# Re-planned split of the B·u tiles between Pool and DVE with paired Pool instructions, and a four-quadrant layout for the B/C projection and its staging buffer

A Trainium2 kernel in raw Bass, reviewed for correctness before it was run.

## The reference

~~~python
import numpy as np
import jax
import jax.numpy as jnp
def _softmax(x, axis=-1):
    return jax.nn.softmax(x, axis=axis)
def _gelu(x):
    return jax.nn.gelu(x, approximate=True)
def _silu(x):
    return jax.nn.silu(x)
def _sigmoid(x):
    return jax.nn.sigmoid(x)
def _layernorm(x, axis=-1, eps=1e-05):
    m = jnp.mean(x, axis=axis, keepdims=True)
    v = jnp.var(x, axis=axis, keepdims=True)
    return (x - m) / jnp.sqrt(v + eps)
def _scatter_add(tgt, idx, src, axis=0):
    return tgt.at[idx].add(src)
def _segment_sum(src, seg, n):
    return jax.ops.segment_sum(src, seg, n)
kernel_name = 'mk_seq_preln_d1_jaxref_r4_bf00db'
def setup_inputs(seed: int=0):
    np.random.seed(seed)
    _w = jnp.asarray
    def _L0_attn_setup():
        import jax, jax.numpy as jnp
        import numpy as np
        D_MODEL = 256
        EXPAND = 2
        D_INNER = EXPAND * D_MODEL
        D_STATE = 16
        D_CONV = 4
        DT_RANK = D_INNER
        BATCH, SEQ = (2, 256)
        EPS = 1e-05
        def _rmsnorm(x, w):
            var = jnp.mean(jnp.square(x), axis=-1, keepdims=True)
            return x * jax.lax.rsqrt(var + EPS) * w
        def _forward(x, rms_w, W_in, conv_w, conv_b, W_x, W_dt, A_log, W_out):
            B, L, _ = x.shape
            residual = x
            xn = _rmsnorm(x, rms_w)
            xr = xn @ W_in
            xs, res = jnp.split(xr, 2, axis=-1)
            xc = jnp.transpose(xs, (0, 2, 1))
            xc = jnp.pad(xc, ((0, 0), (0, 0), (D_CONV - 1, 0)))
            xc = jax.lax.conv_general_dilated(xc, conv_w, window_strides=(1,), padding='VALID', dimension_numbers=('NCH', 'OIH', 'NCH'), feature_group_count=D_INNER)
            xc = xc + conv_b[None, :, None]
            xs = jax.nn.silu(jnp.transpose(xc, (0, 2, 1)))
            x_ssm = xs @ W_x
            dt, Bm, Cm = jnp.split(x_ssm, [D_INNER, D_INNER + D_STATE], axis=-1)
            dt = jax.nn.softplus(dt @ W_dt)
            A = -jnp.exp(A_log)
            A_disc = jnp.exp(A[None, None] * dt[..., None])
            Bx = dt[..., None] * Bm[:, :, None, :] * xs[..., None]
            def step(h, inp):
                Ad_t, Bx_t, C_t = inp
                h = Ad_t * h + Bx_t
                y = jnp.einsum('bdn,bn->bd', h, C_t)
                return (h, y)
            h0 = jnp.zeros((B, D_INNER, D_STATE), xs.dtype)
            _, ys = jax.lax.scan(step, h0, (jnp.transpose(A_disc, (1, 0, 2, 3)), jnp.transpose(Bx, (1, 0, 2, 3)), jnp.transpose(Cm, (1, 0, 2))))
            y = jnp.transpose(ys, (1, 0, 2))
            y = y * jax.nn.silu(res)
            out = y @ W_out
            return residual + out
        key = jax.random.key(seed)
        ks = jax.random.split(key, 9)
        s = 0.02
        return {'x': jax.random.normal(ks[0], (BATCH, SEQ, D_MODEL), jnp.float32), 'rms_w': jnp.ones((D_MODEL,), jnp.float32), 'W_in': jax.random.normal(ks[1], (D_MODEL, 2 * D_INNER), jnp.float32) * s, 'conv_w': jax.random.normal(ks[2], (D_INNER, 1, D_CONV), jnp.float32) * 0.2, 'conv_b': jax.random.normal(ks[3], (D_INNER,), jnp.float32) * 0.02, 'W_x': jax.random.normal(ks[4], (D_INNER, DT_RANK + 2 * D_STATE), jnp.float32) * s, 'W_dt': jax.random.normal(ks[5], (DT_RANK, D_INNER), jnp.float32) * s, 'A_log': jax.random.normal(ks[6], (D_INNER, D_STATE), jnp.float32), 'W_out': jax.random.normal(ks[7], (D_INNER, D_MODEL), jnp.float32) * s}
    _L0_attn_in = _L0_attn_setup()
    def _L0_ffn_setup():
        import jax, jax.numpy as jnp
        import numpy as np
        D_MODEL = 256
        D_FF = 704
        N_EXPERTS = 8
        key = jax.random.key(seed)
        k_in, k1, k2, k3 = jax.random.split(key, 4)
        scale = 0.02
        inputs = jax.random.normal(k_in, (4, N_EXPERTS * 512, D_MODEL), dtype=jnp.float32)
        w1 = jax.random.normal(k1, (N_EXPERTS, D_MODEL, D_FF), dtype=jnp.float32) * scale
        w3 = jax.random.normal(k3, (N_EXPERTS, D_MODEL, D_FF), dtype=jnp.float32) * scale
        w2 = jax.random.normal(k2, (N_EXPERTS, D_FF, D_MODEL), dtype=jnp.float32) * scale
        return {'inputs': inputs, 'w1': w1, 'w3': w3, 'w2': w2}
    _L0_ffn_in = _L0_ffn_setup()
    _d = {'L0_attn_x': _L0_attn_in['x'], 'L0_attn_rms_w': _L0_attn_in['rms_w'], 'L0_attn_W_in': _L0_attn_in['W_in'], 'L0_attn_conv_w': _L0_attn_in['conv_w'], 'L0_attn_conv_b': _L0_attn_in['conv_b'], 'L0_attn_W_x': _L0_attn_in['W_x'], 'L0_attn_W_dt': _L0_attn_in['W_dt'], 'L0_attn_A_log': _L0_attn_in['A_log'], 'L0_attn_W_out': _L0_attn_in['W_out'], 'L0_ffn_w1': _L0_ffn_in['w1'], 'L0_ffn_w3': _L0_ffn_in['w3'], 'L0_ffn_w2': _L0_ffn_in['w2']}
    _x0 = _d['L0_attn_x']
    _d['L0_attn_x'] = jax.random.normal(jax.random.fold_in(jax.random.key(seed), 1), (1, 4096, 256), dtype=_x0.dtype)
    del _x0
    return _d
def reference(L0_attn_x, L0_attn_rms_w, L0_attn_W_in, L0_attn_conv_w, L0_attn_conv_b, L0_attn_W_x, L0_attn_W_dt, L0_attn_A_log, L0_attn_W_out, L0_ffn_w1, L0_ffn_w3, L0_ffn_w2):
    def _L0_attn_ref(x, rms_w, W_in, conv_w, conv_b, W_x, W_dt, A_log, W_out):
        import jax, jax.numpy as jnp
        import numpy as np
        D_MODEL = 256
        EXPAND = 2
        D_INNER = EXPAND * D_MODEL
        D_STATE = 16
        D_CONV = 4
        DT_RANK = D_INNER
        BATCH, SEQ = (2, 256)
        EPS = 1e-05
        def _rmsnorm(x, w):
            var = jnp.mean(jnp.square(x), axis=-1, keepdims=True)
            return x * jax.lax.rsqrt(var + EPS) * w
        def _forward(x, rms_w, W_in, conv_w, conv_b, W_x, W_dt, A_log, W_out):
            B, L, _ = x.shape
            residual = x
            xn = _rmsnorm(x, rms_w)
            xr = xn @ W_in
            xs, res = jnp.split(xr, 2, axis=-1)
            xc = jnp.transpose(xs, (0, 2, 1))
            xc = jnp.pad(xc, ((0, 0), (0, 0), (D_CONV - 1, 0)))
            xc = jax.lax.conv_general_dilated(xc, conv_w, window_strides=(1,), padding='VALID', dimension_numbers=('NCH', 'OIH', 'NCH'), feature_group_count=D_INNER)
            xc = xc + conv_b[None, :, None]
            xs = jax.nn.silu(jnp.transpose(xc, (0, 2, 1)))
            x_ssm = xs @ W_x
            dt, Bm, Cm = jnp.split(x_ssm, [D_INNER, D_INNER + D_STATE], axis=-1)
            dt = jax.nn.softplus(dt @ W_dt)
            A = -jnp.exp(A_log)
            A_disc = jnp.exp(A[None, None] * dt[..., None])
            Bx = dt[..., None] * Bm[:, :, None, :] * xs[..., None]
            def step(h, inp):
                Ad_t, Bx_t, C_t = inp
                h = Ad_t * h + Bx_t
                y = jnp.einsum('bdn,bn->bd', h, C_t)
                return (h, y)
            h0 = jnp.zeros((B, D_INNER, D_STATE), xs.dtype)
            _, ys = jax.lax.scan(step, h0, (jnp.transpose(A_disc, (1, 0, 2, 3)), jnp.transpose(Bx, (1, 0, 2, 3)), jnp.transpose(Cm, (1, 0, 2))))
            y = jnp.transpose(ys, (1, 0, 2))
            y = y * jax.nn.silu(res)
            out = y @ W_out
            return residual + out
        return _forward(x, rms_w, W_in, conv_w, conv_b, W_x, W_dt, A_log, W_out)
    def _L0_ffn_ref(inputs, w1, w3, w2):
        import jax, jax.numpy as jnp
        import numpy as np
        D_MODEL = 256
        D_FF = 704
        N_EXPERTS = 8
        B, T, D = inputs.shape
        E = w1.shape[0]
        C = T // E
        x = inputs.reshape(B, E, C, D)
        gate = jnp.einsum('becd,edf->becf', x, w1)
        up = jnp.einsum('becd,edf->becf', x, w3)
        h = jax.nn.silu(gate) * up
        out = jnp.einsum('becf,efd->becd', h, w2)
        return out.reshape(B, T, D)
    x = L0_attn_x
    x = x + _L0_attn_ref(_layernorm(x, axis=-1), L0_attn_rms_w, L0_attn_W_in, L0_attn_conv_w, L0_attn_conv_b, L0_attn_W_x, L0_attn_W_dt, L0_attn_A_log, L0_attn_W_out)
    x = x + _L0_ffn_ref(_layernorm(x, axis=-1), L0_ffn_w1, L0_ffn_w3, L0_ffn_w2)
    return x
_drawn_inputs = setup_inputs
def setup_inputs(seed=0):
    import zlib
    import numpy as np
    out = dict(_drawn_inputs(seed))
    spreads = {'L0_attn_rms_w': (1.0, 0.2)}
    factors = {}
    for name, (base, spread) in spreads.items():
        noise = np.random.default_rng([zlib.crc32(name.encode()), seed]).standard_normal(out[name].shape)
        drawn = base * np.exp(spread * noise) if base else spread * noise
        out[name] = jnp.asarray(drawn.astype(out[name].dtype))
    for name, factor in factors.items():
        out[name] = (out[name] * factor).astype(out[name].dtype)
    return out
~~~

## The kernel before

This version passed the check below.

Parts that the change does not touch are left out, as marked.

~~~python
import concourse.bass as bass
from concourse import mybir
from contextlib import ExitStack
f32 = mybir.dt.float32
bf16 = mybir.dt.bfloat16
ALU = mybir.AluOpType
ACT = mybir.ActivationFunctionType
def mamba_moe_layer(nc, x, rms_w, W_in, conv_w, conv_b, W_x, W_dt, A_log, W_out, w1, w3, w2, out):
    T, D = x.shape[1], x.shape[2]
    DI, N = A_log.shape
    TAPS = conv_w.shape[2]
    E, _, FF = w1.shape
    P = 128
    TC = T // E
    NT = TC // P
    KD = D // P
    ND = DI // P
    HALO = TAPS - 1
    NG = 2
    GPD = N // NG
    Q = ND * GPD
    NS = Q * NG
    RING = 4
    HC = 4
    LAG = 3
    AHEAD = 3
    SG = 4
    SQ = SG // NG
    POOL_BU = (1, 4, 7, 10, 11, 14, 17, 18, 21, 22, 23, 24, 27, 29)
    DVE_BU = tuple(q for q in range(Q) if q not in POOL_BU)
    POOL_BU_0 = (1, 2, 6, 8, 12, 13, 18, 19, 22, 23, 28, 30)
    DVE_BU_0 = tuple(q for q in range(Q) if q not in POOL_BU_0)
    POOL_BU_E = (1, 4, 7, 8, 10, 11, 14, 16, 19, 20, 21, 23, 25, 26, 29)
    DVE_BU_E = tuple(q for q in range(Q) if q not in POOL_BU_E)
    QH = Q // 2
    HF = TC // 2
    SN = 2 * NG
    LAG_E = 2
    SWITCH = 24
    FT = FF // P
    FR = FF - FT * P
    W = 2 * N
    assert FR * 2 == P and Q % RING == 0 and Q % HC == 0 and TC == 512 and GPD * NG == N and N % SG == 0
    EPS = 1e-5
    ctx = ExitStack()
    with ctx:
        def sb(name, shape, dt=f32):
            return ctx.enter_context(nc.sbuf_tensor(name, shape, dt))
        def pb(name):
            return ctx.enter_context(nc.psum_tensor(name, [P, TC], f32))
        def sem(name):
            return ctx.enter_context(nc.semaphore(name))
# ... lines 53 to 56 left out
        dt_ = sb("dt_", [P, ND, TC])
        xs = sb("xs", [P, ND, TC])
        u = sb("u", [P, ND, TC])
        yt = sb("yt", [P, TC])
        sres = [sb(f"sres{b}", [P, ND, TC]) for b in range(2)]
        xin = sb("xin", [P, NT, D])
        xT = sb("xT", [P, KD, TC])
        xpre = sb("xpre", [P, ND, HALO + TC])
        hb = sb("hb", [P, FT + 1, TC])
        x1 = sb("x1", [P, NT, D])
        xn2 = xin
        bc_s = hb[0:W, FT, :]
        w_a = sb("w_a", [P, KD * 2 * DI])
        wbc = sb("wbc", [P, ND, W])
        wout = sb("wout", [P, ND, D])
        cdiag = sb("cdiag", [P, ND, TAPS - 1, P])
        w13 = sb("w13", [P, KD, 2, FT * P])
        w13t = sb("w13t", [P, KD, P])
        w2s = sb("w2s", [P, FT + 1, D])
        ident = sb("ident", [P, P])
        a_neg = sb("a_neg", [P, ND, N])
        cw = sb("cw", [P, ND, TAPS])
        cb = sb("cb", [P, ND])
        rw = sb("rw", [P, KD])
        state = sb("state", [P, Q, NG])
# ... lines 82 to 91 left out
        wc_kept = nc.dram_tensor("wc_kept", [P, ND * DI], f32, kind="Internal")
        bc_kept = nc.dram_tensor("bc_kept", [W, TC], f32, kind="Internal")
# ... lines 94 to 101 left out
        NB = len(gbank)
        PLAN = [
# ... lines 104 to 114 left out
        SETUP = [
# ... lines 116 to 119 left out
        FIRST = [
# ... lines 121 to 129 left out
        FINAL = [
# ... lines 131 to 138 left out
        LAST = [
# ... lines 140 to 143 left out
        BANKS = {"XT": KD, "OXT": KD}
        WHOLE = ("IN", "CV", "RES", "DT", "GATE", "UP", "TAIL", "YT", "XT", "OXT", "M", "DOWN", "OXH")
# ... lines 146 to 175 left out
        free = [sem(f"free{b}") for b in range(NB)]
        def has_front(i):
            return -1 <= i < E - 1
        def has_scan(i):
# ... lines 180 to 196 left out
        def wait_dt(e, c, d):
            wait_read(e, c - 1, "DT", d)
        def filled(ins, i, name, k):
            ins.then_inc(full[PLACE[i, name, k][0]], 1)
        def read_out(ins, i, name, k):
            ins.then_inc(free[PLACE[i, name, k][0]], 1)
        class Event:
# ... lines 204 to 246 left out
        def before(tiles, q):
            return sum(t < q for t in tiles)
        def pool_bu(c):
            return POOL_BU_0 if c == 0 else POOL_BU_E if c == E - 1 else POOL_BU
        def dve_bu(c):
            return DVE_BU_0 if c == 0 else DVE_BU_E if c == E - 1 else DVE_BU
        def wait_bu(e, c, q):
            if q in pool_bu(c):
                bup_ok.wait(e, c, before(pool_bu(c), q) + 1)
            else:
                bud_ok.wait(e, c, before(dve_bu(c), q) + 1)
        def wait_all_bu(e, c, q):
            bup_ok.wait(e, c, before(pool_bu(c), q))
            bud_ok.wait(e, c, before(dve_bu(c), q))
        def halved(c, q):
            return c == E - 1 and q >= QH
        def spot(c, q):
            if halved(c, q):
                m = q - QH
                return ND // 2 + m // (N // SN) % 2, m % (N // SN) * SN, SN, slice(m // GPD * HF, (m // GPD + 1) * HF)
            return q // GPD, q % GPD * NG, NG, slice(0, TC)
        def scans(c, q):
            return NG * q if not halved(c, q) else NG * QH + SN * (q - QH)
        def tile_of(buf, c, q):
            tile = buf[:, q % RING, :, :]
            return tile.rearrange("p a t -> p (a t)").rearrange("p (n t) -> p n t", n=SN) if halved(c, q) else tile
        def e_of(c, j):
            if c < E - 1 or j < NG * QH:
                return ebank[j % 2][:, :]
            return ebank[j // 2 % 2][:, j % 2 * HF:(j % 2 + 1) * HF]
        def tile_before(c, q, by):
            return (c, q - by) if q >= by else (c - 1, q - by + Q)
        s_small, s_wx_in, s_wdt_in, s_wout_in = sem("s_small"), sem("s_wx_in"), sem("s_wdt_in"), sem("s_wout_in")
# ... lines 280 to 301 left out
        POOL_CONSTS = 10
        spare = (ubank, ybank, *ebank)
        FED = 2
        block = ctx.enter_context(nc.Block())
        def rows(t, c):
            return t[0, bass.ds(c * TC, TC), :].rearrange("(b p) d -> p b d", p=P)
        def run(table, table0, final, last, group, always=False):
            for i in range(E + 1):
                on = {"next": (has_next(i), i + 2, i), "front": (has_front(i), i + 1, i),
# ... lines 311 to 319 left out
        def _(e):
# ... lines 321 to 340 left out
            def load_b(c, g):
                wait_all_bu(e, c - 1, Q - GPD + SQ * (g + 1))
                bc_out.wait(e, c)
                e.dma_start(b_all[:, SG * g:SG * (g + 1), :], bc_kept[SG * g:SG * (g + 1), :].unsqueeze(0).broadcast_to([P, SG, TC])
                            ).then_inc(b_in[g].sem, 16)
            def load_c(c, g):
                ch_ok.wait(e, c - 1, Q - GPD + SQ * (g + 1))
                e.dma_start(c_all[:, SG * g:SG * (g + 1), :], bc_kept[N + SG * g:N + SG * (g + 1), :].unsqueeze(0).broadcast_to([P, SG, TC])
                            ).then_inc(c_in[g].sem, 16)
            wait_read(e, -1, "BC", 0)
            e.dma_start(bc_kept[:, :], bc_s).then_inc(bc_out.sem, 16)
            load_b(0, 1)
            load_c(0, 0)
# ... lines 354 to 358 left out
            load_c(0, 3)
            b_in[0].wait(e, 0)
            wait_read(e, -1, "WC", 2)
            e.dma_start(wc_kept[:, :], wc_first.rearrange("p a b -> p (a b)")).then_inc(s_wk, 16)
# ... lines 363 to 366 left out
            def iteration(i):
# ... lines 368 to 373 left out
                    wait_full(e, i, "RES", ND - 1)
                    e.wait_ge(s_wk, 16)
                    e.dma_start(w_a[:, :], wc_kept[:, :]).then_inc(wc_in.sem, 16)
                if has_next(i) and i > 0:
                    wait_full(e, i - 1, "XT", KD - 1)
                    wait_full(e, i, "OXT", KD - 1)
                    load_x(i + 2)
                if has_front(i):
                    wait_read(e, i, "BC", 0)
                    for g in range(N // SG):
                        b_in[g].wait(e, i)
                        c_in[g].wait(e, i)
                    e.dma_start(bc_kept[:, :], bc_s).then_inc(bc_out.sem, 16)
                if has_back(i) and i < E:
                    if i == E - 1:
                        wait_full(e, i, "OXT", KD - 1)
                        load_x1(i)
                    wait_full(e, i, "UP", FT - 1)
                    load_w13(i)
                if has_front(i):
                    load_b(i + 1, 0)
                    load_c(i + 1, 0)
                    load_b(i + 1, 1)
                if has_next(i):
                    wait_full(e, i, "DT", ND - 1)
# ... lines 399 to 420 left out
        def _(e):
# ... lines 422 to 438 left out
            def front(c, i):
                roots.wait(e, c, 4)
                xn_ok.wait(e, c - 1)
                x1a_ok.wait(e, c - 3)
                mine = st[:, c % 3, :, :]
                scales.by(e.tensor_tensor(mine[:, 3:7:3, :], mine[:, 4:8:3, :], mine[:, 2, :].unsqueeze(1).broadcast_to([P, 2, NT]), ALU.mult))
            def u_of(d):
                def job(c, i):
                    wait_dt(e, c, d)
                    xs_ok.wait(e, c)
                    ub_ok.wait(e, c - 1, d + 1)
                    u_ok.by(e.tensor_tensor(u[:, d, :], dt_[:, d, :], xs[:, d, :], ALU.mult))
                return job
            def bu(c, q):
                d, n, many, tok = spot(c, q)
                u_ok.wait(e, c, d + 1)
                if d == 0 or (c, d) == (0, 1):
                    b_in[n // SG].wait(e, c)
                if c == 0 and before(POOL_BU_0, q) == before(POOL_BU_0, FED):
                    bup_ok.wait(e, 0, before(POOL_BU_0, FED))
                cb, qb = tile_before(c, q, RING)
                ch_ok.wait(e, cb, qb + 1)
                st_ok.wait(e, cb, qb // 2 + 1)
                bup_ok.by(e.tensor_tensor(tile_of(ring, c, q), b_all[:, n:n + many, tok],
                                          u[:, d, tok].unsqueeze(1).broadcast_to([P, many, tok.stop - tok.start]), ALU.mult))
            def group(c, q):
                d, n, many, tok = spot(c, q)
                if (c, q) == (E - 1, Q - 1):
                    many = many // 2
                h_ok.wait(e, c, scans(c, q) + many)
                if q < GPD:
                    c_in[n // SG].wait(e, c)
                y_ok.wait(e, c, q + 1 - HC)
                ch_ok.by(e.tensor_tensor(tile_of(hc, c, q)[:, 0:many, :], tile_of(ring, c, q)[:, 0:many, :], c_all[:, n:n + many, tok], ALU.mult))
                r = q + AHEAD
                if r < Q and r in pool_bu(c):
                    bu(c, r)
                elif r >= Q and has_scan(c + 1) and r - Q in pool_bu(c + 1):
                    bu(c + 1, r - Q)
            def back(c, i):
                roots2.wait(e, c)
                xn2_ok.wait(e, c - 1)
                scales2.by(e.tensor_tensor(st2[:, 3, :], st2[:, 2, :], st2[:, 1, :], ALU.mult))
            front(0, -2)
            front(1, -1)
            for q in range(FED, AHEAD):
                if q in POOL_BU_0:
                    bu(0, q)
            table = [(4, "scan", u_of(ND - 1)), (10, "back", back), (21, "next", front), (24, "front", u_of(0)),
                     (27, "front", u_of(1)), (29, "front", u_of(2))]
            table0 = [(3, "late", u_of(1)), (7, "late", u_of(2)), (10, "late", u_of(3)), (23, "next", front),
                      (27, "front", u_of(0)), (28, "front", u_of(1)), (29, "front", u_of(2))]
            run(table, table0, [(4, "scan", u_of(ND - 1))], [], group)
        @block.vector
        def _(e):
            def taps():
                for d in range(ND):
                    for k in range(TAPS - 1):
                        e.tensor_scalar(cdiag[:, d, k, :], ident[:, :], cw[:, d, k:k + 1], None, ALU.mult).then_inc(s_cd, 1)
            def normal_first():
                scales.wait(e, 0)
                for b in range(NT // 2, NT):
                    xn_ok.by(e.tensor_scalar(xin[:, b, :], xin[:, b, :], st[:, 0, 4, b:b + 1], st[:, 0, 3, b:b + 1], ALU.mult, ALU.add))
            def turned_first():
                e.wait_ge(s_rwl, 16)
                bank = wait_full(e, -2, "XT", 1)
                read_out(e.tensor_scalar(xT[:, 1, :], bank[:, :], rw[:, 1:2], None, ALU.mult), -2, "XT", 1)
            def weights_x():
                e.wait_ge(s_wx_in, 16)
                e.tensor_copy(wbc[:, :, :], wx_ld[:, :, DI:DI + W]).then_inc(s_wb, 1)
                for j in range(ND - 1):
                    if j == 2:
# ... lines 511 to 531 left out
            def feed(q, n):
                u_ok.wait(e, 0, 1)
                bank = wait_full(e, -1, "SEL", q * NG + n)
                read_out(e.tensor_tensor(ring[:, q, n, :], bank[:, :], u[:, 0, :], ALU.mult), -1, "SEL", q * NG + n)
            def fed(c, i):
# ... lines 537 to 541 left out
            def take():
                return e.tensor_copy(taken[:, :], ident[0:1, 0:1])
            def row_stats(c, src, tmp, dst, first, second):
                for b in range(NT):
                    last = e.bn_stats(tmp[:, b, :], src[:, b, :])
# ... lines 547 to 557 left out
            def dt_of(d):
                def job(c, i):
                    soft.wait(e, c, 3 * (d + 1))
                    e_ok.wait(e, c - 1, GPD * NG * (d + 1))
                    u_ok.wait(e, c - 1, d + 1)
                    bank = wait_full(e, i, "DT", d)
                    read_out(e.scalar_tensor_tensor(dt_[:, d, :], bank[:, :], 0.0, xpre[:, d, HALO:HALO + TC], ALU.max, ALU.add), i, "DT", d)
                return job
            def bu(c, q):
                d, n, many, tok = spot(c, q)
                ub_ok.wait(e, c, (ND // 2 + tok.start // HF if halved(c, q) else d) + 1)
                if d == 0 or (c, d) == (0, 1):
                    b_in[n // SG].wait(e, c)
                cb, qb = tile_before(c, q, RING)
                ch_ok.wait(e, cb, qb + 1)
                st_ok.wait(e, cb, qb // 2 + 1)
                ub = ubank[:, (d - ND // 2) * HF:(d - ND // 2 + 1) * HF] if halved(c, q) else ubank[:, :]
                bud_ok.by(e.tensor_tensor(tile_of(ring, c, q), b_all[:, n:n + many, tok],
                                          ub.unsqueeze(1).broadcast_to([P, many, tok.stop - tok.start]), ALU.mult))
            def group(c, q):
                if c > 0 or q >= FED:
                    wait_bu(e, c, q)
                d, n0, many, tok = spot(c, q)
                if tok.start == 0:
                    st_ok.wait(e, c - 1, (d * N + n0) // (2 * NG) + 1)
                else:
                    st_ok.wait(e, c, (q - GPD) // 2 + 1)
                for n in range(many):
                    j = scans(c, q) + n
                    if c == 0 and q == 0:
                        feed(q, n)
                    if c == 0 and q < FED:
                        wait_read(e, -1, "SEL", j)
                    e_ok.wait(e, c, j + 2 - j % 2 if halved(c, q) else j + 1)
                    row = tile_of(ring, c, q)[:, n, :]
                    first = d * N + n0 + n
                    h_ok.by(e.tensor_tensor_scan(row, e_of(c, j), row, initial=all_states[:, first:first + 1],
                                                 op0=ALU.mult, op1=ALU.add))
                if (c, q) == (E - 1, QH):
                    bu(c, q + 1)
                    bu(c, q + 2)
                elif q + 1 < Q and q + 1 in dve_bu(c) and (c, q) != (E - 1, QH + 1):
                    bu(c, q + 1)
                elif q + 1 == Q and has_scan(c + 1):
                    bu(c + 1, 0)
            def gated(d):
                def job(c, i):
                    bank = wait_full(e, i, "YT", d)
                    sr_ok.wait(e, c)
                    mine = sres[c % 2][:, d, :]
                    read_out(e.tensor_tensor(mine, bank[:, :], mine, ALU.mult), i, "YT", d)
                return job
            def m_stats(c, i):
                stats2.wait(e, c - 1)
# ... lines 612 to 621 left out
            def last_c(c, i):
                q = Q - 1
                d, n, many, tok = spot(c, q)
                h_ok.wait(e, c, scans(c, q) + many)
                y_ok.wait(e, c, q + 1 - HC)
                e.tensor_tensor(tile_of(hc, c, q)[:, NG:, :], tile_of(ring, c, q)[:, NG:, :], c_all[:, n + NG:n + many, tok], ALU.mult).then_inc(s_hc, 1)
            def gated_half(g):
                def job(c, i):
# ... lines 630 to 646 left out
            def ahead_hidden(c, i):
                e.wait_ge(s_si, 2)
                wait_read(e, i, "GT", 2)
                tail = hb[FR:P, FT, 0:HF]
                e.tensor_tensor(tail, tail, staged_tail, ALU.mult).then_inc(s_hd, 1)
                wait_read(e, i, "UH", 0)
                e.tensor_tensor(hb[:, 0:2, 0:HF], hb[:, 0:2, 0:HF], staged, ALU.mult).then_inc(s_hd, 1)
            def up_half(i, k, f, many, h):
                bank, mine = wait_full(e, i, "UH", k), hb[:, f:f + many, h * HF:(h + 1) * HF]
                read_out(e.tensor_tensor(mine, mine, bank[:, 0:many * HF].rearrange("p (f t) -> p f t", f=many), ALU.mult), i, "UH", k)
            def normal_last(c, i):
                e.wait_ge(s_rth[1], 3)
                e.tensor_tensor(st2[:, 3, 2:4], st2[:, 2, 2:4], st2[:, 1, 2:4], ALU.mult).then_inc(s_sch[1], 1)
                stored.wait(e, c - 1)
                e.wait_ge(s_sch[1], 1)
                bank = gbank[PLACE[i, "M", 1][0]]
                for b in range(2, NT):
                    e.tensor_scalar(normed(c)[:, b, :], bank[:, (b - 2) * D:(b - 1) * D], st2[:, 1, b:b + 1], st2[:, 3, b:b + 1],
                                    ALU.mult, ALU.add).then_inc(s_xnh[1], 1)
            def turned_last(c, i):
                bank = wait_full(e, i, "OXH", 1)
# ... lines 668 to 672 left out
            def finish(c, i):
# ... lines 674 to 684 left out
                add_rows(i, 3)
            def hidden(f):
                def job(c, i):
                    silu_ok.wait(e, c, 2)
                    bank = wait_full(e, i, "UP", f)
                    read_out(e.tensor_tensor(hb[:, f, :], hb[:, f, :], bank[:, :], ALU.mult), i, "UP", f)
                return job
            def hidden_tail(c, i):
                silu_ok.wait(e, c, 3)
                bank = wait_full(e, i, "TAIL", 0)
                read_out(e.tensor_tensor(hb[FR:P, FT, :], hb[FR:P, FT, :], bank[FR:P, :], ALU.mult), i, "TAIL", 0)
            e.wait_ge(s_id, POOL_CONSTS)
            x_stats(0, -2)
            normal_first()
            weights_x()
            e.wait_ge(s_cw_in, 16)
            for d in range(ND):
                convolve_first(d)
            x_stats(1, -1)
            taps()
            dt_of(0)(0, -1)
            first_u()
            table = [(4, "back", gated(ND - 1)), (8, "back", m_stats), (12, "scan", gated(0)), (17, "front", dt_of(0)),
                     (19, "next", x_stats), (19, "scan", gated(1)), (20, "back", hidden(0)), (20, "back", hidden(1)),
                     (20, "back", hidden_tail), (21, "back", hidden(2)), (22, "back", hidden(3)), (23, "back", hidden(4)),
                     (26, "front", dt_of(1)), (27, "front", dt_of(2)), (30, "scan", gated(2)),
                     (30, "front", dt_of(ND - 1))]
            table0 = [(0, "late", fed), (4, "late", dt_of(1)), (5, "late", dt_of(2)), (9, "late", dt_of(3)),
                      (19, "next", x_stats), (19, "scan", gated(0)), (23, "scan", gated(1)), (27, "front", dt_of(0)),
                      (27, "front", dt_of(1)), (29, "front", dt_of(2)), (30, "scan", gated(2)), (30, "front", dt_of(ND - 1))]
            final = [(4, "back", gated(ND - 1)), (7, "back", m_stats), (12, "scan", gated(0)), (16, "back", hidden(0)),
                     (16, "back", hidden(1)), (16, "back", hidden_tail), (17, "back", hidden(2)), (17, "back", hidden(3)),
                     (18, "back", hidden(4)), (19, "scan", gated(1)), (24, "ahead", gated_half(0)), (25, "ahead", gated_half(1)),
                     (26, "ahead", stats_half(0)), (30, "ahead", gated_half(2))]
            last = [(1, "back", last_c), (1, "back", ahead_hidden), (1, "back", gated_half(3)), (2, "back", lambda c, i: up_half(i, 1, 2, 2, 0)),
                    (2, "back", lambda c, i: up_half(i, 2, 4, 1, 0)),
                    (2, "back", stats_half(1)), (6, "back", normal_last), (6, "back", turned_last), (7, "back", finish)]
            run(table, table0, final, last, group)
        @block.scalar
        def _(e):
            LOG_EXP = "natural_log_exp_and_others"
            e.dma_start(rw[:, :], rms_w.rearrange("(d p) -> p d", p=P), allow_slow_non_contiguous=True).then_inc(s_rwl, 16)
            e.dma_start(cw[:, :, :], conv_w.rearrange("(d p) a k -> p d (a k)", p=P)).then_inc(s_cw_in, 16)
            e.dma_start(cb[:, :], conv_b.rearrange("(d p) -> p d", p=P), allow_slow_non_contiguous=True).then_inc(s_small, 16)
            e.dma_start(a_neg[:, :, :], A_log.rearrange("(d p) n -> p d n", p=P)).then_inc(s_small, 16)
            e.preload_act_table_set(LOG_EXP)
            e.wait_ge(s_id, POOL_CONSTS)
            def group(c, q):
                d, n0, many, tok = spot(c, q)
                wait_dt(e, c, d)
                for n in range(many):
                    j = scans(c, q) + n
                    h_ok.wait(e, c, j - 1 if not halved(c, q) or j == NG * QH else j - j % 2 - 2)
                    e_ok.by(e.activation(e_of(c, j), dt_[:, d, tok], ACT.Exp, scale=a_neg[:, d, n0 + n:n0 + n + 1]))
                if q % 2 == 0 and (q > 0 or c > 0):
                    cs, qs = tile_before(c, q, 2)
                    h_ok.wait(e, cs, scans(cs, qs) + 2 * spot(cs, qs)[2])
                    if halved(cs, qs):
                        ds, ns, _, _ = spot(cs, qs)
# ... lines 744 to 754 left out
            def u_half(c, h):
                u_ok.wait(e, c, ND)
                bud_ok.wait(e, c, before(dve_bu(c), QH + h * GPD))
                ub_ok.by(e.activation(ubank[:, :].rearrange("p (d t) -> p d t", d=ND // 2), u[:, ND // 2:ND, h * HF:(h + 1) * HF], ACT.Copy))
            def u_bank(c, d):
                u_ok.wait(e, c, d + 1)
                bud_ok.wait(e, c, before(dve_bu(c), d * GPD))
                ub_ok.by(e.activation(ubank[:, :], u[:, d, :], ACT.Copy))
            def move(name, k, i, dst, scale=1.0, src=lambda bank: bank[:, :]):
                bank = wait_full(e, i, name, k)
                read_out(e.activation(dst, src(bank), ACT.Copy, scale=scale), i, name, k)
# ... lines 766 to 785 left out
            def turned(name):
# ... lines 787 to 789 left out
                return job
            def before_conv(*ds):
                def job(c, i):
                    for d in ds:
# ... lines 794 to 798 left out
                return job
            def convolved(d):
                def job(c, i):
                    u_ok.wait(e, c - 1, d + 1)
                    move("CV", d, i, xs[:, d, :])
                return job
# ... lines 805 to 823 left out
                e.preload_act_table(ACT.Silu)
                xs_silus(c, i)
                if i == 1:
                    res_silu(c - 1, i - 1)
                e.preload_act_table_set(LOG_EXP)
            def silus_first(c, i):
                halo(c, i)
                e.preload_act_table(ACT.Silu)
                xs_silus(c, i)
                res_silu(c - 1, i - 1)
                e.preload_act_table_set(LOG_EXP)
            def bc_read(c, i):
                bc_out.wait(e, c - 1)
                bank = wait_full(e, i, "BC", 0)
                read_out(e.activation(bc_s, bank[0:W, :], ACT.Copy), i, "BC", 0)
            def y_read(d):
                def job(c, i):
                    y_ok.wait(e, c, GPD * (d + 1))
                    if d > 0:
                        wait_full(e, c, "YT", d - 1)
                    elif c > 0:
                        wait_full(e, c, "YT", ND - 1)
                    yv_ok.by(e.activation(yt[:, :], ybank[:, :], ACT.Copy))
                return job
            def softplus(d):
                def job(c, i):
                    raw, part = wait_full(e, i, "DT", d), xpre[:, d, HALO:HALO + TC]
                    soft.by(e.activation(part, raw[:, :], ACT.Abs))
                    soft.wait(e, c, 3 * d + 1)
                    soft.by(e.activation(part, part, ACT.Exp, scale=-1.0))
                    soft.wait(e, c, 3 * d + 2)
# ... lines 855 to 861 left out
            def wc_rest(h):
# ... lines 863 to 865 left out
                return job
            def residual(*ts):
                def job(c, i):
                    x1_in.wait(e, c)
# ... lines 870 to 879 left out
            def y_half(g):
                def job(c, i):
                    y_ok.wait(e, c, QH + N // SN * (g + 1))
                    if g < 2:
                        wait_full(e, c, "YT", 1)
                    else:
                        wait_full(e, i, "YH", g - 2)
# ... lines 887 to 902 left out
            def rooted_half(h):
                two, done = slice(2 * h, 2 * h + 2), s_rth[h]
                e.wait_ge(s_sth[h], 1)
                e.activation(st2[:, 0, two], mv2[:, two, 1], ACT.Ln, bias=consts[:, 0, 0:1]).then_inc(done, 1)
                e.activation(st2[:, 2, two], mv2[:, two, 0], ACT.Copy, scale=-1.0).then_inc(done, 1)
                e.wait_ge(done, 1)
                e.activation(st2[:, 1, two], st2[:, 0, two], ACT.Exp, scale=-0.5).then_inc(done, 1)
# ... lines 910 to 913 left out
            def ahead_normal(c, i):
                rooted_half(0)
                e.wait_ge(s_rth[0], 3)
                for b in range(2):
                    e.activation(st2[:, 3, b:b + 1], st2[:, 2, b:b + 1], ACT.Copy, scale=st2[:, 1, b:b + 1]).then_inc(s_sch[0], 1)
                stored.wait(e, c - 1)
                e.wait_ge(s_sch[0], 2)
# ... lines 921 to 1004 left out
            def tap(d):
                bank = wait_full(e, -1, "IN", d)
                e.activation(xs[:, d, :], bank[:, :], ACT.Copy, scale=cw[:, d, HALO:TAPS]).then_inc(s_tap, 1)
            def silu_first(d):
                wait_read(e, -1, "IN", d)
# ... lines 1010 to 1014 left out
            e.wait_ge(s_an, 1)
            e.activation(a_neg[:, :, :], a_neg[:, :, :], ACT.Copy, scale=-1.0).then_inc(s_an, 1)
            e.wait_ge(s_an, 2)
            e.preload_act_table(ACT.Silu)
            tap(1)
            e.wait_ge(s_tr, ND)
            e.activation(wxT[:, ND - 1, :], spare[ND - 1][:, :], ACT.Copy).then_inc(s_wx, 1)
            tap(2)
            silu_first(0)
            tap(3)
            silu_first(1)
            silu_first(2)
            e.wait_ge(s_wb, 1)
            e.wait_ge(s_pr, 1)
            e.activation(wc_first[:, :, 0:P], ubank[:, :].rearrange("p (k n) -> p k n", k=ND), ACT.Copy).then_inc(s_wc, 1)
            silu_first(3)
            e.preload_act_table_set(LOG_EXP)
            rooted(1, -1)
            softplus(0)(0, -1)
            bc_read(0, -1)
            table = [(0, "front", before_conv(0)), (1, "front", before_conv(1)), (2, "front", before_conv(2)), (2, "back", y_read(ND - 1)),
                     (3, "front", before_conv(3)), (3, "front", convolved(0)), (4, "front", convolved(1)), (5, "front", convolved(2)), (5, "back", residual(0, 1)),
                     (7, "front", convolved(3)), (8, "front", silus), (9, "back", rooted2), (9, "back", m_copy),
                     (10, "scan", y_read(0)), (11, "front", res(0, 1)), (12, "back", normal2), (13, "front", res(2, 3)),
                     (13, "front", bc_read), (14, "back", turned("OXT")), (16, "front", softplus(0)), (17, "back", gate(0, 1)),
                     (18, "back", gate(2, 3)), (18, "scan", y_read(1)), (19, "back", gate(4)), (19, "back", tails),
                     (20, "back", gate_silus), (22, "next", rooted), (24, "front", softplus(1)), (25, "front", softplus(2)),
                     (27, "scan", y_read(2)), (28, "next", normal_rows(0, 1)), (29, "next", normal_rows(2, 3)), (30, "front", softplus(ND - 1)),
                     (31, "next", turned("XT"))]
            table += [(24, "back", down_on(0)), (26, "back", down_on(1)), (29, "back", down_out(0)),
                      (31, "back", down_out(1))]
            final = [(2, "back", y_read(ND - 1)), (4, "back", residual(0, 1)), (8, "back", rooted2), (8, "back", m_copy), (8, "back", scaled2), (9, "back", normal2),
                     (10, "scan", y_read(0)), (10, "back", turned("OXT")), (13, "back", gate(0, 1)), (14, "back", gate(2, 3)),
                     (15, "back", gate(4)), (15, "back", tails), (16, "back", gate_silus), (16, "scan", y_read(1)), (19, "back", down_on(0)),
# ... lines 1049 to 1064 left out
        def _(e):
            def product(out_ap, terms):
                for n, (a, b) in enumerate(terms):
                    last = e.matmul(out_ap, a, b, start=(n == 0), stop=(n == len(terms) - 1))
                return last
            def cols(n):
                return slice(n * P, (n + 1) * P)
            def turn_block(bank, b, src):
# ... lines 1073 to 1100 left out
            def spread(n):
                if n == 0:
                    wait_read(e, -1, "BC", 0)
                bank = wait_free(e, -1, "SEL", n)
                filled(e.matmul(bank[:, :], ident[:, n:n + 1].broadcast_to([P, P]), hb[:, FT, :], start=True, stop=True), -1, "SEL", n)
            def due(i, q):
# ... lines 1107 to 1110 left out
                return [(i, t) for t in range(q - (LAG if q == SWITCH else LAG_E), q - LAG_E + 1)]
            def group(i, q):
                for c, t in due(i, q):
                    if not has_scan(c):
# ... lines 1115 to 1214 left out
            def contract_last(b):
                def job(c, i):
                    bank, tok = wait_free(e, i, "DN", b), cols(b)
                    w2_in.wait(e, c)
                    order = (*range(FT), FT) if b < 2 else (FT, FT - 1, 0, 1, 2, 3)
# ... lines 1220 to 1257 left out
                def job(c, i):
                    wait_read(e, i, "IN", d)
                    if c == 1 and d == 0:
                        e.wait_ge(s_cd, ND * (TAPS - 1))
                    bank = gbank[PLACE[i, "CV", d][0]]
                    filled(add_on(bank[:, :], [(cdiag[:, d, k, :], xpre[:, d, k:k + TC]) for k in range(TAPS - 1)]), i, "CV", d)
                return job
            def bc(c, i):
                if c == 0:
                    e.wait_ge(s_wb, 1)
                xs_ok.wait(e, c)
                bank = wait_free(e, i, "BC", 0)
                filled(product(bank[0:W, :], [(wbc[:, k, :], xs[:, k, :]) for k in range(ND)]), i, "BC", 0)
            def dt_in(d):
                def job(c, i):
                    if c == 0:
                        e.wait_ge(s_wc, 1)
                        xs_ok.wait(e, c)
                        if d == 1:
                            wait_read(e, -1, "WC", 0)
                        elif d > 1:
                            wait_read(e, -1, "WC", 1)
                            wait_read(e, -1, "WC", 2)
                    else:
                        wc_in.wait(e, c - 1)
# ... lines 1283 to 1286 left out
            def project(t):
                def job(c, i):
                    e.wait_ge(s_wout_in, 16)
                    wait_read(e, i, "YT", ND - 1)
                    x1a_ok.wait(e, c, 2 * t + 2)
                    bank = gbank[PLACE[i, "M", t][0]]
# ... lines 1293 to 1336 left out
            weights_c()
            bank_bc = wait_free(e, -1, "BC", 0)
            bank_dt = wait_free(e, -1, "DT", 0)
            e.wait_ge(s_wb, 1)
            for k in range(2):
                xs_ok.wait(e, 0, k + 1)
                e.matmul(bank_bc[0:W, :], wbc[:, k, :], xs[:, k, :], start=(k == 0), stop=False)
            e.wait_ge(s_wc, 1)
            for k in range(ND):
                xs_ok.wait(e, 0, k + 1)
                last = e.matmul(bank_dt[:, :], wc_first[:, k, cols(0)], xs[:, k, :], start=(k == 0), stop=(k == ND - 1))
            filled(last, -1, "DT", 0)
# ... lines 1349 to 1372 left out
_INS = ["L0_attn_x", "L0_attn_rms_w", "L0_attn_W_in", "L0_attn_conv_w", "L0_attn_conv_b", "L0_attn_W_x", "L0_attn_W_dt",
        "L0_attn_A_log", "L0_attn_W_out", "L0_ffn_w1", "L0_ffn_w3", "L0_ffn_w2"]
def kernel(**inputs):
# ... lines 1376 to 1381 left out
    for name in _INS:
        a = _np.ascontiguousarray(inputs[name])
        arrays[f"in_{name}_dram"] = a
        args.append(nc.dram_tensor(f"in_{name}_dram", a.shape, _mybir.dt.from_np(a.dtype), kind="ExternalInput").ap())
    shape = inputs["L0_attn_x"].shape
    args.append(nc.dram_tensor("out_dram", shape, f32, kind="ExternalOutput").ap())
# ... lines 1388 to 1391 left out
~~~

## The change

The change cuts fixed instruction costs in the steady chunks. Pool forms two B·u tiles or two `u` blocks with one instruction, the tile split between Pool and DVE is rebalanced, and DVE tile 21 is issued after the first FFN products. The B/C projection is written as four 32-partition token blocks of 128 columns, so ScalarE evacuates 128 columns on all partitions instead of 512 columns on 32. The result is staged in an idle window of `yt` on its way to `bc_kept`. The first residual half also moves one step earlier.

~~~diff
--- before.py
+++ after.py
@@ -25,9 +25,11 @@
     LAG = 3
     AHEAD = 3
     SG = 4
     SQ = SG // NG
-    POOL_BU = (1, 4, 7, 10, 11, 14, 17, 18, 21, 22, 23, 24, 27, 29)
+    POOL_BU = (1, 2, 7, 10, 11, 14, 15, 19, 20, 22, 23, 24, 26, 29)
+    TWO = (10, 14, 22)
+    BEHIND = 21
     DVE_BU = tuple(q for q in range(Q) if q not in POOL_BU)
     POOL_BU_0 = (1, 2, 6, 8, 12, 13, 18, 19, 22, 23, 28, 30)
     DVE_BU_0 = tuple(q for q in range(Q) if q not in POOL_BU_0)
     POOL_BU_E = (1, 4, 7, 8, 10, 11, 14, 16, 19, 20, 21, 23, 25, 26, 29)
@@ -65,8 +67,10 @@
         hb = sb("hb", [P, FT + 1, TC])
         x1 = sb("x1", [P, NT, D])
         xn2 = xin
         bc_s = hb[0:W, FT, :]
+        bc_b = yt[:, 0:P]
+        BC_AFTER = (1, 0)
         w_a = sb("w_a", [P, KD * 2 * DI])
         wbc = sb("wbc", [P, ND, W])
         wout = sb("wout", [P, ND, D])
         cdiag = sb("cdiag", [P, ND, TAPS - 1, P])
@@ -257,8 +261,10 @@
                 bud_ok.wait(e, c, before(dve_bu(c), q) + 1)
         def wait_all_bu(e, c, q):
             bup_ok.wait(e, c, before(pool_bu(c), q))
             bud_ok.wait(e, c, before(dve_bu(c), q))
+        def steady(c):
+            return 0 < c < E - 1
         def halved(c, q):
             return c == E - 1 and q >= QH
         def spot(c, q):
             if halved(c, q):
@@ -382,9 +388,9 @@
                     wait_read(e, i, "BC", 0)
                     for g in range(N // SG):
                         b_in[g].wait(e, i)
                         c_in[g].wait(e, i)
-                    e.dma_start(bc_kept[:, :], bc_s).then_inc(bc_out.sem, 16)
+                    e.dma_start(bc_kept[:, :].rearrange("m (b t) -> b m t", b=NT), bc_b).then_inc(bc_out.sem, 16)
                 if has_back(i) and i < E:
                     if i == E - 1:
                         wait_full(e, i, "OXT", KD - 1)
                         load_x1(i)
@@ -448,8 +454,16 @@
                     xs_ok.wait(e, c)
                     ub_ok.wait(e, c - 1, d + 1)
                     u_ok.by(e.tensor_tensor(u[:, d, :], dt_[:, d, :], xs[:, d, :], ALU.mult))
                 return job
+            def u_two(d):
+                def job(c, i):
+                    for k in (d, d + 1):
+                        wait_dt(e, c, k)
+                    xs_ok.wait(e, c)
+                    ub_ok.wait(e, c - 1, d + 2)
+                    e.tensor_tensor(u[:, d:d + 2, :], dt_[:, d:d + 2, :], xs[:, d:d + 2, :], ALU.mult).then_inc(u_ok.sem, 2)
+                return job
             def bu(c, q):
                 d, n, many, tok = spot(c, q)
                 u_ok.wait(e, c, d + 1)
                 if d == 0 or (c, d) == (0, 1):
@@ -460,8 +474,20 @@
                 ch_ok.wait(e, cb, qb + 1)
                 st_ok.wait(e, cb, qb // 2 + 1)
                 bup_ok.by(e.tensor_tensor(tile_of(ring, c, q), b_all[:, n:n + many, tok],
                                           u[:, d, tok].unsqueeze(1).broadcast_to([P, many, tok.stop - tok.start]), ALU.mult))
+            def bu_two(c, q):
+                d, n, many, tok = spot(c, q)
+                u_ok.wait(e, c, d + 1)
+                if d == 0:
+                    b_in[n // SG].wait(e, c)
+                    b_in[(n + NG) // SG].wait(e, c)
+                cb, qb = tile_before(c, q + 1, RING)
+                ch_ok.wait(e, cb, qb + 1)
+                st_ok.wait(e, cb, qb // 2 + 1)
+                dst = ring[:, q % RING:q % RING + 2, :, :].rearrange("p a n t -> p (a n) t")
+                e.tensor_tensor(dst, b_all[:, n:n + 2 * NG, :], u[:, d, :].unsqueeze(1).broadcast_to([P, 2 * NG, TC]), ALU.mult
+                                ).then_inc(bup_ok.sem, 2)
             def group(c, q):
                 d, n, many, tok = spot(c, q)
                 if (c, q) == (E - 1, Q - 1):
                     many = many // 2
@@ -470,9 +496,11 @@
                     c_in[n // SG].wait(e, c)
                 y_ok.wait(e, c, q + 1 - HC)
                 ch_ok.by(e.tensor_tensor(tile_of(hc, c, q)[:, 0:many, :], tile_of(ring, c, q)[:, 0:many, :], c_all[:, n:n + many, tok], ALU.mult))
                 r = q + AHEAD
-                if r < Q and r in pool_bu(c):
+                if steady(c) and r in TWO:
+                    bu_two(c, r)
+                elif r < Q and r in pool_bu(c) and not (steady(c) and r - 1 in TWO):
                     bu(c, r)
                 elif r >= Q and has_scan(c + 1) and r - Q in pool_bu(c + 1):
                     bu(c + 1, r - Q)
             def back(c, i):
@@ -483,13 +511,11 @@
             front(1, -1)
             for q in range(FED, AHEAD):
                 if q in POOL_BU_0:
                     bu(0, q)
-            table = [(4, "scan", u_of(ND - 1)), (10, "back", back), (21, "next", front), (24, "front", u_of(0)),
-                     (27, "front", u_of(1)), (29, "front", u_of(2))]
-            table0 = [(3, "late", u_of(1)), (7, "late", u_of(2)), (10, "late", u_of(3)), (23, "next", front),
-                      (27, "front", u_of(0)), (28, "front", u_of(1)), (29, "front", u_of(2))]
-            run(table, table0, [(4, "scan", u_of(ND - 1))], [], group)
+            table = [(2, "scan", u_two(2)), (10, "back", back), (21, "next", front), (28, "front", u_two(0))]
+            table0 = [(3, "late", u_of(1)), (7, "late", u_of(2)), (10, "late", u_of(3)), (23, "next", front), (28, "front", u_two(0))]
+            run(table, table0, [(2, "scan", u_two(2))], [], group)
         @block.vector
         def _(e):
             def taps():
                 for d in range(ND):
@@ -573,8 +599,11 @@
                 st_ok.wait(e, cb, qb // 2 + 1)
                 ub = ubank[:, (d - ND // 2) * HF:(d - ND // 2 + 1) * HF] if halved(c, q) else ubank[:, :]
                 bud_ok.by(e.tensor_tensor(tile_of(ring, c, q), b_all[:, n:n + many, tok],
                                           ub.unsqueeze(1).broadcast_to([P, many, tok.stop - tok.start]), ALU.mult))
+            def bu_behind(c, i):
+                if steady(c):
+                    bu(c, BEHIND)
             def group(c, q):
                 if c > 0 or q >= FED:
                     wait_bu(e, c, q)
                 d, n0, many, tok = spot(c, q)
@@ -595,9 +624,9 @@
                                                  op0=ALU.mult, op1=ALU.add))
                 if (c, q) == (E - 1, QH):
                     bu(c, q + 1)
                     bu(c, q + 2)
-                elif q + 1 < Q and q + 1 in dve_bu(c) and (c, q) != (E - 1, QH + 1):
+                elif q + 1 < Q and q + 1 in dve_bu(c) and (c, q) != (E - 1, QH + 1) and not (steady(c) and q + 1 == BEHIND):
                     bu(c, q + 1)
                 elif q + 1 == Q and has_scan(c + 1):
                     bu(c + 1, 0)
             def gated(d):
@@ -705,9 +734,9 @@
             dt_of(0)(0, -1)
             first_u()
             table = [(4, "back", gated(ND - 1)), (8, "back", m_stats), (12, "scan", gated(0)), (17, "front", dt_of(0)),
                      (19, "next", x_stats), (19, "scan", gated(1)), (20, "back", hidden(0)), (20, "back", hidden(1)),
-                     (20, "back", hidden_tail), (21, "back", hidden(2)), (22, "back", hidden(3)), (23, "back", hidden(4)),
+                     (20, "back", hidden_tail), (20, "scan", bu_behind), (21, "back", hidden(2)), (22, "back", hidden(3)), (23, "back", hidden(4)),
                      (26, "front", dt_of(1)), (27, "front", dt_of(2)), (30, "scan", gated(2)),
                      (30, "front", dt_of(ND - 1))]
             table0 = [(0, "late", fed), (4, "late", dt_of(1)), (5, "late", dt_of(2)), (9, "late", dt_of(3)),
                       (19, "next", x_stats), (19, "scan", gated(0)), (23, "scan", gated(1)), (27, "front", dt_of(0)),
@@ -832,14 +861,19 @@
                 xs_silus(c, i)
                 res_silu(c - 1, i - 1)
                 e.preload_act_table_set(LOG_EXP)
             def bc_read(c, i):
-                bc_out.wait(e, c - 1)
                 bank = wait_full(e, i, "BC", 0)
-                read_out(e.activation(bc_s, bank[0:W, :], ACT.Copy), i, "BC", 0)
+                if c == 0:
+                    read_out(e.activation(bc_s, bank[0:W, :], ACT.Copy), i, "BC", 0)
+                else:
+                    wait_full(e, i, "YT", BC_AFTER[i > 0])
+                    read_out(e.activation(bc_b, bank[:, 0:P], ACT.Copy), i, "BC", 0)
             def y_read(d):
                 def job(c, i):
                     y_ok.wait(e, c, GPD * (d + 1))
+                    if has_front(i) and d == BC_AFTER[i > 0] + 1:
+                        bc_out.wait(e, c + 1)
                     if d > 0:
                         wait_full(e, c, "YT", d - 1)
                     elif c > 0:
                         wait_full(e, c, "YT", ND - 1)
@@ -1032,9 +1066,9 @@
             rooted(1, -1)
             softplus(0)(0, -1)
             bc_read(0, -1)
             table = [(0, "front", before_conv(0)), (1, "front", before_conv(1)), (2, "front", before_conv(2)), (2, "back", y_read(ND - 1)),
-                     (3, "front", before_conv(3)), (3, "front", convolved(0)), (4, "front", convolved(1)), (5, "front", convolved(2)), (5, "back", residual(0, 1)),
+                     (3, "front", before_conv(3)), (3, "front", convolved(0)), (4, "front", convolved(1)), (4, "back", residual(0)), (5, "front", convolved(2)), (5, "back", residual(1)),
                      (7, "front", convolved(3)), (8, "front", silus), (9, "back", rooted2), (9, "back", m_copy),
                      (10, "scan", y_read(0)), (11, "front", res(0, 1)), (12, "back", normal2), (13, "front", res(2, 3)),
                      (13, "front", bc_read), (14, "back", turned("OXT")), (16, "front", softplus(0)), (17, "back", gate(0, 1)),
                      (18, "back", gate(2, 3)), (18, "scan", y_read(1)), (19, "back", gate(4)), (19, "back", tails),
@@ -1266,9 +1300,13 @@
                 if c == 0:
                     e.wait_ge(s_wb, 1)
                 xs_ok.wait(e, c)
                 bank = wait_free(e, i, "BC", 0)
-                filled(product(bank[0:W, :], [(wbc[:, k, :], xs[:, k, :]) for k in range(ND)]), i, "BC", 0)
+                for k in range(ND):
+                    for b in range(NT):
+                        last = e.matmul(bank[b * W:(b + 1) * W, 0:P], wbc[:, k, :], xs[:, k, cols(b)], start=(k == 0), stop=(k == ND - 1),
+                                        skip_group_check=True)
+                filled(last, i, "BC", 0)
             def dt_in(d):
                 def job(c, i):
                     if c == 0:
                         e.wait_ge(s_wc, 1)
~~~

## The check

The check is the build for the chip, then a run in the instruction-level simulator with its race detector on. The run must end, and the outputs must be finite and agree with the reference within bounds. The ways it can end:

A. it passes
B. a data race: two accesses to the same memory (SBUF, PSUM or DRAM) that nothing orders, a PSUM bank conflict among them
C. a semaphore race: a wait that different increments can meet, or an increment or clear that is not ordered with a wait and can change what the wait sees
D. deadlock or hang: instructions wait on each other for ever, whether the build finds the cycle, the simulator stops, or the run times out
E. NaN or inf turns up in an output or on the way
F. wrong values: finite, but they differ from the reference by more than the check allows
G. a read of memory that was never written or still holds another tile's data, or an access out of bounds
H. the build refuses the kernel: no space, an operand or instruction that the hardware rules do not allow, or a check of the builder such as low-precision accumulation
I. the chip stops the program with an error

## The review, before the run

**Staging in `yt` (new reuse).**
- For `i > 0`, `y_read(0)` runs at ACT step 10 and `bc_read` at step 13. `bc_read` first does `wait_full(e, i, "YT", BC_AFTER[i > 0])`, so PE has finished with `yt`.
- SP reads `bc_b` only after `wait_read(e, i, "BC", 0)`.
- The next writer, `y_read(1)` at step 18, waits `bc_out.wait(e, c + 1)`. That is the chunk being staged, since `c = i`.
- SP reaches this DMA after waiting for RES and, where `has_next(i)` holds, OXT to be full. ACT consumes both by step 14, so step 18 closes no cycle.
- Chunk 0 keeps `bc_s` in its matmul, copy and DMA. Nothing shown rewrites `bc_s` later, so dropping the old `bc_out` wait is harmless.
- For `i = 0` the code needs `bc_read` between `y_read(1)` and `y_read(2)`. ACT's `table0` is not shown. DVE's gating at 19, 23 and 30 makes that order plausible.

**BC matmul.**
- Output block `b` sits on partitions 32b..32b+31, a legal column tile.
- The groups interleave in one bank, but each `start` clears bits only in its own quadrant (the Trainium skill, "PSUM — Partial Sum Buffer"). `k = 1..3` therefore accumulates correctly.
- After BC, columns 128–511 have clear bits in every quadrant. That would hurt an ACT-seeded accumulation placed next in the bank. `BC` was never in `WHOLE`, and CV follows IN. So a seeded successor looks excluded.
- Only `bank[:, 0:P]` is read, and all of it is written.

**DMA layout.** Source partition `b*32+m`, column `t` goes to `bc_kept[m, b*128+t]`. Flat order agrees. The shapes are `[4,32,128]` and `[128,128]`, while every other visible DMA matches shapes. The SBUF side stays two-dimensional, which respects the partition rule. A builder shape check would refuse it.

**Counts.**
- `POOL_BU` has 14 entries before and after, so the chunk bases of `bup_ok` and `bud_ok` hold.
- Pool issues 1, 2, 7, (10,11), (14,15), 19, 20, (22,23), 24, 26, 29. Each pair adds 2, and the second tile is skipped by `r - 1 in TWO`.
- `u_ok` gets 4 per chunk: `u_two(0)` at 28 and `u_two(2)` at 2. Chunk 7 gets the latter through its own table.
- A compute increment of 2 is new among the visible lines.

**Ring slots.** 10, 14 and 22 are all 2 mod 4, so a pair is slots 2:4 with one `d`. `bu_two(10)` needs `ch_ok` 8 and `st_ok` 4. ACT group 8 supplies the latter after tile 7's scan. The other pairs have the same form.

**Tile 2 on Pool.** `bu(c+1, 2)` follows ch 31 and waits `st_ok(c, 16)`, made in ACT group (c+1, 0). That group needs scans through 63, which DVE finishes without later Pool work. `b_in[1]` is loaded earlier in SP order.

**B loads.** In the steady chunks Pool no longer waits `b_in[2]` directly. Tile 20 is ordered through DVE's wait at tile 4, then `h_ok`. The old code relied on the same chain for `b_in[1]`.

**`BEHIND`.** `bud_ok` order is kept, and tile 21 is issued before group 21. `u_bank(c, 3)` now needs tile 21, which sits behind `hidden`, which needs `gate_silus` at ACT step 20. If `u_bank(c, 3)` came before that on ACT, the engines would lock. The first DVE tile with `d = 3` is 25, so a later position is natural.

**`u_two` hazards.** It waits both DT reads, `xs_ok`, and `ub_ok.wait(e, c - 1, d + 2)`. `convolved(2)` at ACT 5 now needs Pool step 2. The earlier `convolved(3)` at 7 needed Pool step 4, the same distance.

**Residual split.** `residual(0)` follows `convolved(1)`, and `residual(1)` follows `convolved(2)`. This fits M0 taking the bank that `convolved(1)` frees.

**Numerics.** Same products and sums in fp32.

Least trusted: the unequal-shape DMA into `bc_kept`, then the unseen ACT positions.

A 63%, B 5%, C 2%, D 9%, E 1%, F 5%, G 2%, H 12%, I 1%.

Forecast: A.

## The result

The version passed the check. It also gave the right result on a Trainium2 chip.

## Which parts matter

Each of these was run through the same check:

- the change without its part at lines 464 to 474 (from `def group(c, q):`) of the kernel before: passed the check
- the change without its part at lines 842 to 1270 (from `if d > 0:`) of the kernel before: failed with a data race ("RaceCondition: Single-core race (core 0) / WRITE(yt) without proper synchronization with prior op READ(yt) that updates s_bc_out to 32, but this WRITE only waited on s_bc_out >= 16. The prior op is SDMA packets on HWDGE queue of SP (qSPDynamicHW) engines 0,1,2,3 (#25 on engine 0). / Prior Instruction I-97 :  SP DMACopy wait:S[s_c_in3]>=16 out=[dt.float32@bc_kept_set:[[128, 4], [512, 32], [1, 128]]] in=[dt.float32@yt_set:[[512, 128], [1, 1], [1, 128]]] queue=qSPDynamicHW mode=Copy oob_is_err=True cce_op=AluOpType.bypass single_packet=False ant_dge_precook")

## Why

**Staging the projection in `yt`.** This is the riskiest place, and a run decides it. Before its copy `bc_read` does `wait_full(e, i, "YT", BC_AFTER[i > 0])`, so the bank that consumes `yt` is full before `bc_b = yt[:, 0:P]` is written. SP starts its DMA after `wait_read(e, i, "BC", 0)`. The next `y_read` must then wait until that DMA has finished reading, which is the added `bc_out.wait(e, c + 1)`.

The run without lines 842 to 1270 lost that wait and failed. The detector says the write to `yt` "only waited on s_bc_out >= 16" while the read "updates s_bc_out to 32". The count fits the first loop trip: the chunk 0 DMA in the preamble brings the semaphore to 16, and the DMA at `i = 0` stages chunk 1 and brings it to 32. That DMA's printed wait, `S[s_c_in3]>=16`, matches `c_in[g].wait(e, i)` at `i = 0`.

With `BC_AFTER = (1, 0)` the guarded writer is `y_read(2)` at `i = 0` and `y_read(1)` later. `y_read(ND - 1)` never matches `d == BC_AFTER[i > 0] + 1`. A wait for `c` instead of `c + 1` would have asked for 16 again and left the same gap (not run).

The full count matters. The message places the DMA on engines 0,1,2,3. The Trainium skill, "DMA: Bandwidth & Descriptors", says that an HWDGE copy on k engines adds the other 16 − k at once. On this trip only 32 means that all the data has moved. Two of these DMAs are never in flight together, because SP waits on every `b_in[g]` and `c_in[g]` first, and those loads need the earlier DMA.

**The unequal DMA shapes.** The message prints the lowered patterns: `[[128, 4], [512, 32], [1, 128]]` out and `[[512, 128], [1, 1], [1, 128]]` in. Both name 16384 elements in the same flat order. Partition `b * 32 + m` goes to row `m`, columns `128 * b` onward, and `load_b` and `load_c` still read rows of 512.

**Four accumulation groups in one bank.** `W` is 32, so `bank[b * W:(b + 1) * W, 0:P]` gives each block its own quadrant. The Trainium skill, "PSUM — Partial Sum Buffer", gives the zero region as bank by quadrant. Each `start` at `k = 0` therefore leaves the other three groups alone. Two blocks inside one quadrant, in different columns and interleaved this way, would have lost partial sums (not run).

**Pool pairs.** Tiles 10, 14 and 22 are all 2 modulo 4, so `ring[:, q % RING:q % RING + 2, :, :]` is slots 2 and 3. Each pair has one `d`, and its four states are 4–7, 12–15 and 12–15.

For 10 and 11, `tile_before(c, q + 1, RING)` gives tile 7: `ch_ok` 8 and `st_ok` 4. Tile 10 alone would need `ch_ok` 7 and the same `st_ok` 4. The pair therefore adds only a wait on Pool's own preceding product. An odd start would move the `st_ok` count or run past the ring (not run).

The pair increments by 2, and its second tile is skipped by `r - 1 in TWO`. The run without lines 464 to 474 uses single tiles and also passed, so pairing leaves the totals alone.

**Counts elsewhere.** `POOL_BU` has 14 entries before and after. `u_two(0)` and `u_two(2)` give four `u_ok` increments per chunk after chunk 0. `bu_behind` comes after group 20's own issue point is suppressed and before group 21 waits for the tile, so the order of `bud_ok` stays. A steady chunk run with a table that lacks it would never form tile 21 (not run).

**Not settled.** The second run removed three pieces together: the wait, the residual split and the new matmul. It convicts only the wait. The residual split, `u_two` and `BEHIND` were not left out alone. Their safety rests on the pass and on the printed lines, with parts of the tables and the `Event` class left out.

## On a chip

This version also gave the right result on a Trainium2 chip, so for that run nothing stayed open. A simulator pass alone leaves open whether the silicon clears PSUM bits per bank and quadrant as the four interleaved groups need, which rests on the PSUM skill page. How the timing would vary over further chip runs rests on nothing shown.

## The review in hindsight

The forecast was right, and the step that decided it was the right one: "The next writer, `y_read(1)` at step 18, waits `bc_out.wait(e, c + 1)`. That is the chunk being staged, since `c = i`." The run without that wait raced on exactly this buffer.

The argument was worked for `i > 0` and called only "plausible" for `i = 0`, yet the race reported without the wait concerns the DMA at `i = 0`. The line itself covers that trip: `BC_AFTER[0] + 1` is 2, so `y_read(2)` waits for chunk 1.

The place named as least trusted, the unequal-shape DMA, was legal. The review's own flat-order check already showed that the addresses agree, and only acceptance by the builder was open.

The pair analysis gave `ch_ok` 8 and `st_ok` 4 but did not compare them with the single tile's 7 and 4. That comparison shows that pairing adds no wait on another engine. The run without the pairs shows that they leave the totals unchanged.

## What to carry to other kernels

When a buffer is borrowed as a staging area for a DMA, find the next writer of that buffer on every trip and check that it waits for the completion of this trip's DMA, with the semaphore value worked out. A write that is ordered only behind an earlier DMA's count races with this one, as the run without the wait shows. When accumulation groups that each issue their own `start` are interleaved in one PSUM bank, check that each output block keeps to 32-partition quadrants of its own. When two tiles are merged into one instruction, check that the increment still counts both and that the merged waits cover both tiles, with the later count on each semaphore.
